# A change to a kernel

A Trainium2 kernel in raw Bass for eight cores. Each change is traced through the code before it is run; then its result is given, and at the end why.

## The inputs

From the reference program:

~~~python
kernel_name = 'mk_xattn_ffn_d1_seqx_r2_7c7620'
~~~

The reference program's inputs, by name, type and shape, before any split over the cores:

~~~text
x: float32 [4, 2048, 512]
ctx_1024: float32 [4, 77, 512]
fside_Bx16xSxS2_0: float32 [4, 16, 2048, 77]
L0_xattn_wq_w: float32 [512, 512]
L0_xattn_wk_w: float32 [512, 512]
L0_xattn_wv_w: float32 [512, 512]
L0_xattn_proj_w: float32 [512, 512]
L0_xattn_proj_b: float32 [512]
L0_ffn_w_fc: float32 [2048, 512]
L0_ffn_b_fc: float32 [2048]
L0_ffn_w_proj: float32 [512, 2048]
L0_ffn_b_proj: float32 [512]
~~~

## The kernel

This version passes the check below. Parts that the changes do not touch are left out, as marked.

~~~python
from contextlib import ExitStack
import numpy as np
import concourse.bass as bass
from concourse import mybir
ALU = mybir.AluOpType
ACT = mybir.ActivationFunctionType
AX_X = mybir.AxisListType.X
F32 = mybir.dt.float32
F32R = mybir.dt.float32r
BF16 = mybir.dt.bfloat16
I32 = mybir.dt.int32
CORES = 8
P = 128
HEADS = 16
EPS = 1e-5
BLOCK = 32
M_BITS = 3
EXPONENT = 0x7F800000
TINY = 2.0 ** -126
MAGIC = 1.5 * 2.0 ** (23 - M_BITS)
def at_least(eng, sem, value):
    if value > 0:
        eng.wait_ge(sem, value)
def xattn_ffn(nc, x, ctx_t, bias, wq, wk, wv, wp, proj_b, w_fc, b_fc, w_proj, b_proj, out, b_scratch):
    S, D = x.shape
    KEYS = ctx_t.shape[1]
    F = w_fc.shape[0]
    DC, FC = D // P, F // P
    HD = D // HEADS
    HG = P // HD
    G = HEADS // HG
    GK = HG * KEYS
    SC = HEADS * KEYS
    HH = HEADS // 2
    NPT = -(-GK // P)
    PR = -(-GK // NPT)
    STARTS = [min(c * PR, GK - PR) for c in range(NPT)]
    VD = HD + 1
    GV = HG * VD
    TILES = S // P
    QT = 4
    NB, XB = F // BLOCK, D // BLOCK
    B_FC, B_PROJ, B_OUT, BS = 0, F // D, F // D + 1, F // D + 2
    BR = BS * D // P
    WCH = F // D
    WCHUNKS = 2 * (F // (WCH * P))
    assert TILES == 2 * QT and G == 4 and WCH == 4 and HG * HD == P and WCHUNKS == 8
    stack = ExitStack()
    with stack:
        def sb(name, shape, dt):
            return stack.enter_context(nc.sbuf_tensor(name, shape, dt))
        def sem(name):
            return stack.enter_context(nc.semaphore(name))
        def by_block(ap, n):
            return ap.rearrange("p (n k) -> p n k", n=n)
        def spread(ap, n, k):
            return ap.unsqueeze(2).to_broadcast([P, n, k])
        ident = sb("ident", [P, P], F32)
        ident_bf = sb("ident_bf", [P, P], BF16)
        wq_hi = sb("wq_hi", [P, DC, D], F32R)
        wq_lo = sb("wq_lo", [P, DC, D], F32R)
        wp_hi = sb("wp_hi", [P, DC, D], F32R)
        wp_lo = sb("wp_lo", [P, DC, D], F32R)
        wfc_t = sb("wfc_t", [P, DC, F], BF16)
        wpj_t = sb("wpj_t", [P, FC, D], BF16)
        keys_hi = sb("keys_hi", [P, G, GK], F32R)
        keys_lo = sb("keys_lo", [P, G, GK], F32R)
        pairs = sb("pairs", [P, G * NPT * (GV + P)], F32)
        vals = pairs[:, 0:G * NPT * GV].rearrange("p (g c n) -> p g c n", g=G, c=NPT)
        prob_t = pairs[:, G * NPT * GV:].rearrange("p (g n) -> p g n", g=G)
        x_all = sb("x_all", [P, TILES, D], F32)
        pick = sb("pick", [P, BS, P], BF16)
        b_rows = sb("b_rows", [P, D], BF16)
        ctx_sb = sb("ctx_sb", [P, DC, KEYS], F32)
        v_rows = sb("v_rows", [P, HEADS, VD], F32)
        bias_in = sb("bias_in", [P, 2, SC], F32)
        xn = sb("xn", [P, QT, D], F32)
        xn_hi = sb("xn_hi", [P, DC, QT * P], F32R)
        xn_lo = sb("xn_lo", [P, DC, QT * P], F32R)
        q_hi = sb("q_hi", [P, 2, G, QT * P], F32R)
        q_lo_first = sb("q_lo_first", [P, G, QT, P], F32R)
        prob = sb("prob", [P, 2, SC], F32)
        o_rows = sb("o_rows", [P, D], F32)
        o_hi = sb("o_hi", [P, G, P], F32R)
        o_lo = sb("o_lo", [P, G, P], F32R)
# ... lines 86 to 121 left out
        psum = stack.enter_context(nc.psum_tensor("psum", [P, 8 * 512], F32))
        banks = psum[:].rearrange("p (b n) -> p b n", b=8)
        bank = [banks[:, b, :] for b in range(8)]
        TP_BANKS, AV_BANK, TO_BANK, PJ_BANK = (5, 4), 6, 4, 5
        K_BANK, V_BANK = 4, 6
        T1_BANKS = (0, 1, 2, 3, 4, 5, 6, 7)
        T3_BANKS, D_BANKS, T4_BANK = (0, 1, 0, 5) + (0,) * (TILES - 4), (4, 5), 6
        av = banks[:, AV_BANK:AV_BANK + 2, 0:2 * GV].rearrange("p b (h v) -> p b h v", v=VD)
        ident_zero, ident_ready, zeroed = sem("ident_zero"), sem("ident_ready"), sem("zeroed")
        x_loaded = [sem(f"x_loaded{t}") for t in range(TILES)]
        wq_loaded = [sem(f"wq_loaded{i}") for i in range(2)]
        wk_loaded, wv_loaded, wp_loaded = sem("wk_loaded"), sem("wv_loaded"), sem("wp_loaded")
        ctx_loaded, b_loaded = sem("ctx_loaded"), sem("b_loaded")
        b_hi_ready, b_rest_ready, b_mid_ready = sem("b_hi_ready"), sem("b_rest_ready"), sem("b_mid_ready")
        pick_steps = sem("pick_steps")
        b_lo_ready, b_stored, b_rows_ready = sem("b_lo_ready"), sem("b_stored"), sem("b_rows_ready")
        bias_loaded = [sem(f"bias_loaded{i}") for i in range(2)]
        vals_placed = sem("vals_placed")
        wq_hi_ready, wq_lo_ready = sem("wq_hi_ready"), sem("wq_lo_ready")
        wp_hi_ready, wp_lo_ready = sem("wp_hi_ready"), sem("wp_lo_ready")
        k_done, keys_hi_ready, keys_lo_ready = sem("k_done"), sem("keys_hi_ready"), sem("keys_lo_ready")
        v_done, v_rows_ready = sem("v_done"), sem("v_rows_ready")
        ln1_stats, ln1_moments, ln1_ve, ln1_rstd = sem("ln1_stats"), sem("ln1_moments"), sem("ln1_ve"), sem("ln1_rstd")
        xn_ready, t1_done, xn_hi_ready, xn_lo_ready = sem("xn_ready"), sem("t1_done"), sem("xn_hi_ready"), sem("xn_lo_ready")
        q_done, q_hi_ready, q_lo_ready = sem("q_done"), sem("q_hi_ready"), sem("q_lo_ready")
        s_done, biased, max_ready, exp_ready = sem("s_done"), sem("biased"), sem("max_ready"), sem("exp_ready")
        t2_done, prob_t_ready, av_done = sem("t2_done"), sem("prob_t_ready"), sem("av_done")
# ... lines 149 to 153 left out
        wchunk_sum, wchunk_q, wchunk_t, wchunk_out = sem("wchunk_sum"), sem("wchunk_q"), sem("wchunk_t"), sem("wchunk_out")
# ... lines 155 to 157 left out
        x_sum, xq_ready, t3_done, xq_t_ready = sem("x_sum"), sem("xq_ready"), sem("t3_done"), sem("xq_t_ready")
        u_done, gelu_ready, h_sum_pool = sem("u_done"), sem("gelu_ready"), sem("h_sum_pool")
        h_amax, h_exp, h_mag, h_sum = sem("h_amax"), sem("h_exp"), sem("h_mag"), sem("h_sum")
        hq_ready, t4_done, hq_t_ready = sem("hq_ready"), sem("t4_done"), sem("hq_t_ready")
        d_done, y_ready, y_stored = sem("d_done"), sem("y_ready"), sem("y_stored")
        Q_AT = {1: (0, 1), 2: (2, 3)}
        W_AT = {t: (t,) for t in range(TILES)}
        WQ_AT = {1: (2,), 2: (3, 4), 3: (5,), 4: (6,), 5: (7,)}
        NORM_AT = {4: (0,), 5: (1,)}
        PREP_AT = {6: (0, 1), 7: (2,)}
        WARM_UP = 48
        DVE_PARTS = [(0, 1)] * (TILES - 1) + [(0, 1, 2, 3)]
        POOL_PARTS = [(2, 3)] * (TILES - 1) + [()]
        def parts_before(parts, t, k):
            return sum(len(p) for p in parts[:t]) + parts[t].index(k)
        def chunks_before(step):
            return sum(len(c) for s, c in W_AT.items() if s < step)
        runs = []
        for c in range(NPT):
            i = STARTS[c] if c == 0 else STARTS[c - 1] + PR
            while i < STARTS[c] + PR:
                h, k = divmod(i, KEYS)
# ... lines 180 to 184 left out
        def _(sp):
            def load_x(t):
                sp.dma_start(x_all[:, t, :], x[t * P:(t + 1) * P, :]).then_inc(x_loaded[t], 16)
            def load_weight(dst, src, loaded):
                sp.dma_start(dst, src.rearrange("(r p) d -> p r d", p=P)).then_inc(loaded, 16)
            def load_b(src, first, n):
                rows = slice(first * (D // P), (first + n) * (D // P))
                sp.dma_start(b_raw[rows], src.rearrange("(r n) -> r n", n=P)).then_inc(b_loaded, 16)
            def place_b():
                sp.wait_ge(b_lo_ready, 1)
                sp.dma_start(b_scratch.rearrange("t (r n) -> r t n", n=P), b_terms).then_inc(b_stored, 16)
                sp.wait_ge(b_stored, 16)
                sp.wait_ge(zeroed, 8)
                sp.dma_start(b_rows[0:3 * BS, :], b_scratch.rearrange("t (s n) -> (t s) n", n=D)).then_inc(b_rows_ready, 16)
            def load_bias(t):
                at_least(sp, biased, 2 * (t - 1))
                sp.dma_start(bias_in[:, t % 2, :], bias[t * P:(t + 1) * P, :]).then_inc(bias_loaded[t % 2], 16)
            def load_chunk(c):
                at_least(sp, wchunk_q, c - 1)
                if c < WCHUNKS // 2:
                    src = w_fc[c * WCH * P:(c + 1) * WCH * P, :].rearrange("(r p) d -> p r d", p=P)
                    dst = hid[:, c % 2, :].rearrange("p (r d) -> p r d", r=WCH)
                else:
                    r = c - WCHUNKS // 2
                    src, dst = w_proj[r * P:(r + 1) * P, :], hid[:, c % 2, :]
                sp.dma_start(dst, src).then_inc(wchunk_loaded[c % 2], 16)
            def place_values():
                sp.wait_ge(v_rows_ready, 1)
                sp.wait_ge(zeroed, 7)
                for c, r, k, n, h in runs:
                    src = v_rows[k:k + n].rearrange("k (g h) v -> k g h v", h=HG)[:, :, h, :]
                    sp.dma_start(vals[r:r + n, :, c, h * VD:(h + 1) * VD], src).then_inc(vals_placed, 16)
            for t in range(QT):
                load_x(t)
            load_weight(ctx_sb[:], ctx_t, ctx_loaded)
            load_b(b_fc, B_FC, F // D)
            load_b(proj_b, B_PROJ, 1)
            load_b(b_proj, B_OUT, 1)
            load_weight(wk_raw, wk, wk_loaded)
            for i in range(2):
                part = slice(i * (D // 2), (i + 1) * (D // 2))
                load_weight(wq_raw[:, :, part], wq[:, part], wq_loaded[i])
            for t in range(QT, TILES):
# ... lines 228 to 239 left out
            for t in range(TILES):
                sp.wait_ge(y_ready, t + 1)
                sp.dma_start(out[t * P:(t + 1) * P, :], x_all[:, t, :]).then_inc(y_stored, 16)
            sp.wait_ge(y_stored, 16 * TILES)
        @block.gpsimd
        def _(pool):
            nc.gpsimd.memset(eps[:], EPS).then_inc(zeroed, 1)
            nc.gpsimd.memset(neg_half[:], -0.5).then_inc(zeroed, 1)
            nc.gpsimd.memset(neg_one[:], -1.0).then_inc(zeroed, 1)
            nc.gpsimd.memset(ident[:], 0.0).then_inc(ident_zero, 1)
            nc.gpsimd.memset(ident_bf[:], 0.0).then_inc(ident_zero, 1)
            pool.wait_ge(ident_zero, 2)
            for m in (ident, ident_bf):
                nc.gpsimd.affine_select(out=m[:], in_=m[:], compare_op=ALU.not_equal, fill=1.0, base=0,
                                        pattern=[[-1, P]], channel_multiplier=1).then_inc(ident_ready, 1)
            def rstd1(pair):
                tiles = slice(pair * 2, (pair + 1) * 2)
                pool.wait_ge(ln1_moments, (pair + 1) * 2)
                nc.gpsimd.tensor_tensor(ve1[:, tiles], mv1[:, tiles, 1], eps[:], ALU.add).then_inc(ln1_ve, 1)
                pool.wait_ge(ln1_ve, pair + 1)
                nc.gpsimd.tensor_tensor(rs1[:, tiles], ve1[:, tiles], neg_half[:], ALU.pow).then_inc(ln1_rstd, 1)
            def quantize_weights(c):
                w, magic = by_block(hid[:, c % 2, :], NB), spread(hmag[:, c % 2, :], NB, BLOCK)
                pool.wait_ge(wchunk_mag, c + 1)
                nc.gpsimd.tensor_tensor(w, w, magic, ALU.add).then_inc(wchunk_sum, 1)
                at_least(pool, wchunk_t, 2 * (c - 1))
                pool.wait_ge(wchunk_sum, c + 1)
                nc.gpsimd.tensor_tensor(by_block(hq[:, c % 2, :], NB), w, magic, ALU.subtract).then_inc(wchunk_q, 1)
            def place_pick():
                nc.gpsimd.memset(pick[:], 0.0).then_inc(pick_steps, 1)
                for term in range(3):
                    pool.wait_ge(pick_steps, term + 1)
                    nc.gpsimd.affine_select(out=pick[:], in_=pick[:], compare_op=ALU.not_equal, fill=1.0,
                                            base=-BS * term, pattern=[[-1, BS], [0, P]],
                                            channel_multiplier=1).then_inc(pick_steps, 1)
            def split_b():
                pool.wait_ge(b_loaded, 3 * 16)
                nc.gpsimd.tensor_copy(b_terms[:, 0, :], b_raw).then_inc(b_hi_ready, 1)
                pool.wait_ge(b_hi_ready, 1)
                nc.gpsimd.tensor_tensor(b_rest, b_raw, b_terms[:, 0, :], ALU.subtract).then_inc(b_rest_ready, 1)
                pool.wait_ge(b_rest_ready, 1)
                nc.gpsimd.tensor_copy(b_terms[:, 1, :], b_rest).then_inc(b_mid_ready, 1)
                pool.wait_ge(b_mid_ready, 1)
                nc.gpsimd.tensor_tensor(b_terms[:, 2, :], b_rest, b_terms[:, 1, :], ALU.subtract).then_inc(b_lo_ready, 1)
            def rstd2(t):
                col = slice(t, t + 1)
                pool.wait_ge(ln2_moments, t + 1)
                nc.gpsimd.tensor_tensor(ve2[:, col], mv2[:, t, 1:2], eps[:, 0:1], ALU.add).then_inc(ln2_ve, 1)
                nc.gpsimd.tensor_tensor(nm2[:, col], mv2[:, t, 0:1], neg_one[:], ALU.mult)
                pool.wait_ge(ln2_ve, t + 1)
                nc.gpsimd.tensor_tensor(rs2[:, col], ve2[:, col], neg_half[:, 0:1], ALU.pow).then_inc(ln2_rstd, 1)
                pool.wait_ge(ln2_rstd, t + 1)
                nc.gpsimd.tensor_tensor(nmr2[:, col], nm2[:, col], rs2[:, col], ALU.mult).then_inc(ln2_scales, 1)
            def quantize_x(t):
                pool.wait_ge(x_sum, t + 1)
                at_least(pool, t3_done, t - 1)
                nc.gpsimd.tensor_tensor(by_block(xq[:, t % 2, :], XB), by_block(xn2[:, t % 2, :], XB),
                                        spread(xmag[:, t % 2, :], XB, BLOCK), ALU.subtract).then_inc(xq_ready, 1)
            rstd1(0)
            rstd1(1)
            nc.gpsimd.memset(keys_hi[:].bitcast(F32), 0.0).then_inc(zeroed, 1)
            nc.gpsimd.memset(keys_lo[:].bitcast(F32), 0.0).then_inc(zeroed, 1)
            nc.gpsimd.memset(v_rows[:], 1.0).then_inc(zeroed, 1)
            nc.gpsimd.memset(vals, 0.0).then_inc(zeroed, 1)
            nc.gpsimd.memset(b_rows[:], 0.0).then_inc(zeroed, 1)
            split_b()
            place_pick()
            rstd1(2)
            rstd1(3)
            quantize_weights(0)
            pool.wait_ge(wp_hi_ready, 1)
            nc.gpsimd.tensor_tensor(wp_lo[:], wp_raw, wp_hi[:].bitcast(F32), ALU.subtract).then_inc(wp_lo_ready, 1)
            quantize_weights(1)
            for t in range(TILES):
                for s in PREP_AT.get(t, ()):
                    quantize_x(s)
                for c in WQ_AT.get(t, ()):
                    quantize_weights(c)
                if t >= 2:
                    rstd2(t - 2)
            def hidden_sums(t):
                pool.wait_ge(h_mag, t + 1)
                for k in POOL_PARTS[t]:
                    rows = by_block(hid_slot[t % 3][:, k * D:(k + 1) * D], XB)
                    nc.gpsimd.tensor_tensor(rows, rows, spread(hmag[:, t % 2, k * XB:(k + 1) * XB], XB, BLOCK),
                                            ALU.add).then_inc(h_sum_pool, 1)
            def quantize_hidden(t):
                at_least(pool, t4_done, 2 * (t - 1))
                for k in range(4):
                    if k in DVE_PARTS[t]:
                        pool.wait_ge(h_sum, parts_before(DVE_PARTS, t, k) + 1)
                    else:
                        pool.wait_ge(h_sum_pool, parts_before(POOL_PARTS, t, k) + 1)
                    part = slice(k * D, (k + 1) * D)
                    nc.gpsimd.tensor_tensor(by_block(hq[:, t % 2, part], XB), by_block(hid_slot[t % 3][:, part], XB),
                                            spread(hmag[:, t % 2, k * XB:(k + 1) * XB], XB, BLOCK),
                                            ALU.subtract).then_inc(hq_ready, 1)
# ... lines 337 to 345 left out
        def _(act):
            def evacuate_xn(t):
                act.wait_ge(t1_done, t + 1)
                at_least(act, q_done, t // QT * G)
                cols = slice(t % QT * P, (t % QT + 1) * P)
                nc.scalar.copy(xn_hi[:, :, cols], bank[T1_BANKS[t]].rearrange("p (c n) -> p c n", c=DC)
                               ).then_inc(xn_hi_ready, 1)
            def evacuate_q(half, g, b):
                act.wait_ge(q_done, half * G + g + 1)
                nc.scalar.copy(q_hi[:, half, g, :], bank[b]).then_inc(q_hi_ready, 1)
            def exponentials(t, first, groups):
                for g in range(first, first + groups):
                    act.wait_ge(max_ready, 2 * t + g // 2 + 1)
                    for h in range(g * HG, (g + 1) * HG):
                        part = prob[:, t % 2, h * KEYS:(h + 1) * KEYS]
                        last = nc.scalar.activation(part, part, ACT.Exp, bias=nmx[:, t % 2, h:h + 1])
                    last.then_inc(exp_ready, 1)
            def evacuate_probs(t, g):
                if g == 0:
                    at_least(act, av_done, 2 * t)
                act.wait_ge(t2_done, G * t + g + 1)
                nc.scalar.copy(prob_t[0:PR, g, :], bank[TP_BANKS[g % 2]][0:PR, 0:NPT * P]).then_inc(prob_t_ready, 1)
            def evacuate_o(t):
                act.wait_ge(to_done, t + 1)
                at_least(act, pj_done, t)
                nc.scalar.copy(o_hi[:].rearrange("p a b -> p (a b)"), bank[TO_BANK]).then_inc(o_hi_ready, 1)
            def evacuate_weights(c):
                for hf in range(2):
                    act.wait_ge(wchunk_t, 2 * c + hf + 1)
                    src = bank[2 + hf].bitcast(BF16)
                    if c < WCHUNKS // 2:
                        act.wait_ge(v_done, 1)
                        dst = wfc_t[:].rearrange("p k (c r m) -> p c r k m", r=WCH, m=P)[:, c, 2 * hf:2 * hf + 2]
                        src = src.rearrange("p (r k m) -> p r k m", r=2, k=DC)
                    else:
                        act.wait_ge(wp_lo_ready, 1)
                        r = c - WCHUNKS // 2
                        dst = wpj_t[:, hf * (FC // 2):(hf + 1) * (FC // 2), r * P:(r + 1) * P]
                        src = src.rearrange("p (k m) -> p k m", m=P)
                    nc.scalar.copy(dst, src).then_inc(wchunk_out, 1)
            def normalize2(t):
                act.wait_ge(ln2_scales, t + 1)
                at_least(act, xq_ready, t - 1)
                nc.scalar.activation(xn2[:, t % 2, :], x_all[:, t, :], ACT.Identity, bias=nmr2[:, t:t + 1],
                                     scale=rs2[:, t:t + 1]).then_inc(xn2_ready, 1)
            def evacuate_xq(t):
                act.wait_ge(t3_done, t + 1)
                at_least(act, u_done, 4 * (t - 1))
                nc.scalar.copy(xq_t[:, t % 2].rearrange("p a b -> p (a b)"),
                               bank[T3_BANKS[t]].bitcast(BF16)[:, 0:D]).then_inc(xq_t_ready, 1)
            def gelu(t, k):
                part = hid_slot[t % 3][:, k * D:(k + 1) * D]
                act.wait_ge(u_done, 4 * t + k + 1)
                at_least(act, hq_ready, 4 * (t - 2))
                nc.scalar.activation(part, bank[k], ACT.Gelu).then_inc(gelu_ready, 1)
            def evacuate_hq(t, hf):
                act.wait_ge(t4_done, 2 * t + hf + 1)
                at_least(act, d_done, t - 1)
                nc.scalar.copy(hq_t[:, t % 2, hf * (FC // 2):(hf + 1) * (FC // 2), :].rearrange("p a b -> p (a b)"),
                               bank[T4_BANK + hf].bitcast(BF16)).then_inc(hq_t_ready, 1)
            def upper_wq(i):
                part = slice(i * (D // 2), (i + 1) * (D // 2))
                act.wait_ge(wq_loaded[i], 16)
                nc.scalar.copy(wq_hi[:, :, part], wq_raw[:, :, part]).then_inc(wq_hi_ready, 1)
# ... lines 410 to 414 left out
            for h in range(HG):
                rows = slice(h * HD, (h + 1) * HD)
                nc.scalar.mul(keys_hi[rows, :, h * KEYS:(h + 1) * KEYS],
                              bank[K_BANK][rows, 0:GK].rearrange("p (g k) -> p g k", g=G),
                              float(HD) ** -0.5).then_inc(keys_hi_ready, 1)
            upper_wq(1)
            evacuate_q(0, 0, 0)
# ... lines 422 to 490 left out
        def _(dve):
            def moments1(pair):
                tiles = (2 * pair, 2 * pair + 1)
                for t in tiles:
                    dve.wait_ge(x_loaded[t], 16)
                    nc.vector.bn_stats(st1[:, t, :], x_all[:, t, :]).then_inc(ln1_stats, 1)
                for t in tiles:
                    dve.wait_ge(ln1_stats, t + 1)
                    nc.vector.bn_aggr(mv1[:, t, :], st1[:, t, :]).then_inc(ln1_moments, 1)
            def normalize1(t):
                dve.wait_ge(ln1_rstd, t // 2 + 1)
                at_least(dve, t1_done, t - QT + 1)
                nc.vector.tensor_scalar(xn[:, t % QT, :], x_all[:, t, :], mv1[:, t, 0:1], rs1[:, t:t + 1],
                                        ALU.subtract, ALU.mult).then_inc(xn_ready, 1)
            def lower_xn(t):
                cols = slice(t % QT * P, (t % QT + 1) * P)
                dve.wait_ge(xn_hi_ready, t + 1)
                nc.vector.tensor_tensor(xn_lo[:, :, cols], bank[T1_BANKS[t]].rearrange("p (c n) -> p c n", c=DC),
                                        xn_hi[:, :, cols].bitcast(F32), ALU.subtract).then_inc(xn_lo_ready, 1)
            def lower_wq(i):
                part = slice(i * (D // 2), (i + 1) * (D // 2))
                dve.wait_ge(wq_hi_ready, i + 1)
                nc.vector.tensor_tensor(wq_lo[:, :, part], wq_raw[:, :, part], wq_hi[:, :, part].bitcast(F32),
                                        ALU.subtract).then_inc(wq_lo_ready, 1)
            def lower_q(half, g, b):
                dve.wait_ge(q_hi_ready, half * G + g + 1)
                nc.vector.tensor_tensor(q_lo[half][:, g], bank[b].rearrange("p (t n) -> p t n", n=P),
                                        q_hi[:, half, g, :].bitcast(F32).rearrange("p (t n) -> p t n", n=P),
                                        ALU.subtract).then_inc(q_lo_ready, 1)
            def bias_added(t, hf):
                cols = slice(hf * HH * KEYS, (hf + 1) * HH * KEYS)
                dve.wait_ge(bias_loaded[t % 2], 16 * (t // 2 + 1))
                dve.wait_ge(s_done, 2 * t + hf + 1)
                at_least(dve, t2_done, G * (t - 1))
                nc.vector.tensor_tensor(prob[:, t % 2, cols].rearrange("p (g n) -> p g n", g=2),
                                        banks[:, 2 * hf:2 * hf + 2, 0:GK],
                                        bias_in[:, t % 2, cols].rearrange("p (g n) -> p g n", g=2),
                                        ALU.add).then_inc(biased, 1)
            def maxima(t, hf):
                cols = slice(hf * HH * KEYS, (hf + 1) * HH * KEYS)
                dve.wait_ge(biased, 2 * t + hf + 1)
                nc.vector.tensor_reduce(nmx[:, t % 2, hf * HH:(hf + 1) * HH],
                                        prob[:, t % 2, cols].rearrange("p (h k) -> p h k", h=HH),
                                        AX_X, ALU.max, negate=True).then_inc(max_ready, 1)
            def normalize_o(t):
                dve.wait_ge(av_done, 2 * t + 2)
                sums = rz[:].rearrange("p (b h) -> p b h", b=2)
                nc.vector.reciprocal(sums, av[:, :, :, HD]).then_inc(rz_ready, 1)
                dve.wait_ge(rz_ready, t + 1)
                at_least(dve, to_done, t)
                if t == 0:
                    dve.wait_ge(b_stored, 16)
                nc.vector.tensor_tensor(o_rows[:].rearrange("p (b h d) -> p b h d", b=2, h=HH), av[:, :, :, 0:HD],
                                        sums.unsqueeze(3).to_broadcast([P, 2, HH, HD]), ALU.mult).then_inc(o_ready, 1)
            def lower_o(t):
                dve.wait_ge(o_hi_ready, t + 1)
                nc.vector.tensor_tensor(o_lo[:].rearrange("p a b -> p (a b)"), bank[TO_BANK],
                                        o_hi[:].rearrange("p a b -> p (a b)").bitcast(F32),
                                        ALU.subtract).then_inc(o_lo_ready, 1)
            def residual(t):
                dve.wait_ge(pj_done, t + 1)
                nc.vector.tensor_tensor(x_all[:, t, :], bank[PJ_BANK], x_all[:, t, :], ALU.add).then_inc(x2_ready, 1)
            def weight_maxima(c, hf):
                half = slice(hf * (F // 2), (hf + 1) * (F // 2))
                dve.wait_ge(wchunk_loaded[c % 2], 16 * (c // 2 + 1))
                nc.vector.tensor_reduce(ham[:, hf * (NB // 2):(hf + 1) * (NB // 2)], by_block(hid[:, c % 2, half], NB // 2),
                                        AX_X, ALU.max, apply_absolute_value=True).then_inc(wchunk_amax, 1)
            def scale_weights(c):
                dve.wait_ge(wchunk_amax, 2 * c + 2)
                nc.vector.tensor_scalar(hexp, ham[:].bitcast(I32), EXPONENT, None,
                                        ALU.bitwise_and).then_inc(wchunk_exp, 1)
                dve.wait_ge(wchunk_exp, c + 1)
                at_least(dve, wchunk_q, c - 1)
                nc.vector.tensor_scalar(hmag[:, c % 2, :], ham[:], TINY, MAGIC,
                                        ALU.max, ALU.mult).then_inc(wchunk_mag, 1)
            def stats2(t):
                dve.wait_ge(x2_ready, t + 1)
                nc.vector.bn_stats(st2[:, t, :], x_all[:, t, :]).then_inc(ln2_stats, 1)
            def moments2(t):
                dve.wait_ge(ln2_stats, t + 1)
                nc.vector.bn_aggr(mv2[:, t, :], st2[:, t, :]).then_inc(ln2_moments, 1)
            def maxima_x(t):
                dve.wait_ge(xn2_ready, t + 1)
                nc.vector.tensor_reduce(xam[:, t % 2, :], by_block(xn2[:, t % 2, :], XB), AX_X, ALU.max,
                                        apply_absolute_value=True).then_inc(x_amax, 1)
            def exponents_x(t):
                dve.wait_ge(x_amax, t + 1)
                nc.vector.tensor_scalar(xex[:, t % 2, :], xam[:, t % 2, :].bitcast(I32), EXPONENT, None,
                                        ALU.bitwise_and).then_inc(x_exp, 1)
            def constants_x(t):
                dve.wait_ge(x_exp, t + 1)
                nc.vector.tensor_scalar(xmag[:, t % 2, :], xex[:, t % 2, :].bitcast(F32), TINY, MAGIC, ALU.max,
                                        ALU.mult).then_inc(x_mag, 1)
            def sums_x(t):
                dve.wait_ge(x_mag, t + 1)
                rows = by_block(xn2[:, t % 2, :], XB)
                nc.vector.tensor_tensor(rows, rows, spread(xmag[:, t % 2, :], XB, BLOCK), ALU.add).then_inc(x_sum, 1)
            def maxima_h(t, hf):
                half = slice(hf * (F // 2), (hf + 1) * (F // 2))
                dve.wait_ge(gelu_ready, 4 * t + 2 * hf + 2)
                nc.vector.tensor_reduce(ham[:, hf * (NB // 2):(hf + 1) * (NB // 2)],
                                        by_block(hid_slot[t % 3][:, half], NB // 2), AX_X, ALU.max,
                                        apply_absolute_value=True).then_inc(h_amax, 1)
            def exponents_h(t):
                dve.wait_ge(h_amax, 2 * t + 2)
                nc.vector.tensor_scalar(hexp, ham[:].bitcast(I32), EXPONENT, None,
                                        ALU.bitwise_and).then_inc(h_exp, 1)
            def constants_h(t):
                dve.wait_ge(h_exp, t + 1)
                nc.vector.tensor_scalar(hmag[:, t % 2, :], ham[:], TINY, MAGIC, ALU.max,
                                        ALU.mult).then_inc(h_mag, 1)
            def sums_h(t, k):
                dve.wait_ge(h_mag, t + 1)
                rows = by_block(hid_slot[t % 3][:, k * D:(k + 1) * D], XB)
                nc.vector.tensor_tensor(rows, rows, spread(hmag[:, t % 2, k * XB:(k + 1) * XB], XB, BLOCK),
                                        ALU.add).then_inc(h_sum, 1)
            def result(t):
                dve.wait_ge(d_done, t + 1)
                nc.vector.tensor_tensor(x_all[:, t, :], bank[D_BANKS[t % 2]], x_all[:, t, :], ALU.add).then_inc(y_ready, 1)
            for pair in range(QT // 2):
                moments1(pair)
# ... lines 612 to 699 left out
            for t in range(1, TILES + 3):
# ... lines 701 to 730 left out
                if t >= TILES:
                    result(t - 3)
        @block.tensor
        def _(pe):
            def transpose_xn(t):
                pe.wait_ge(xn_ready, t + 1)
                for c in range(DC):
                    last = nc.tensor.transpose(bank[T1_BANKS[t]][:, c * P:(c + 1) * P], xn[:, t % QT, c * P:(c + 1) * P], ident[:])
                last.then_inc(t1_done, 1)
            def queries(half, g, b):
                pe.wait_ge(xn_hi_ready, (half + 1) * QT)
                if half == 0:
                    pe.wait_ge(xn_lo_ready, g + 1)
                out_rows = slice(g * P, (g + 1) * P)
                for c in range(DC):
                    nc.tensor.matmul(bank[b], wq_hi[:, c, out_rows], xn_hi[:, c, :], start=c == 0, stop=False)
                pe.wait_ge(xn_lo_ready, (half + 1) * QT)
                for c in range(DC):
                    nc.tensor.matmul(bank[b], wq_hi[:, c, out_rows], xn_lo[:, c, :], start=False, stop=False)
                if half == 0:
                    pe.wait_ge(wq_lo_ready, g * 2 // G + 1)
                for c in range(DC):
                    last = nc.tensor.matmul(bank[b], wq_lo[:, c, out_rows], xn_hi[:, c, :], start=False, stop=c == DC - 1)
                last.then_inc(q_done, 1)
            def scores(t, hf):
                half, i = t // QT, t % QT
                rows = slice(i * P, (i + 1) * P)
                at_least(pe, biased, 2 * (t - 1) + hf + 1)
                if hf == 1:
                    at_least(pe, wchunk_out, 2 * chunks_before(t - 1))
                pe.wait_ge(q_lo_ready, 2 * G if half else 2 * hf + 2 if t == 0 else G if t < 3 else G + 2)
                for g in (2 * hf, 2 * hf + 1):
                    dst = bank[g][:, 0:GK]
                    nc.tensor.matmul(dst, q_hi[:, half, g, rows], keys_hi[:, g, :], start=True, stop=False)
                    nc.tensor.matmul(dst, q_hi[:, half, g, rows], keys_lo[:, g, :], start=False, stop=False)
                    last = nc.tensor.matmul(dst, q_lo[half][:, g, i], keys_hi[:, g, :], start=False, stop=True)
                last.then_inc(s_done, 1)
            def transpose_probs(t, g):
                pe.wait_ge(exp_ready, G * t + g + 1)
                if g == 0:
                    at_least(pe, x2_ready, t - 1)
                elif g == 1:
                    at_least(pe, o_lo_ready, t)
                else:
                    pe.wait_ge(prob_t_ready, G * t + g - 1)
                for c in range(NPT):
                    first = g * GK + STARTS[c]
                    last = nc.tensor.transpose(bank[TP_BANKS[g % 2]][0:PR, c * P:(c + 1) * P],
                                               prob[:, t % 2, first:first + PR], ident[:])
                last.then_inc(t2_done, 1)
            def products(t, g):
                if g == 0:
                    at_least(pe, o_ready, t)
                pe.wait_ge(prob_t_ready, G * t + g + 1)
                dst = bank[AV_BANK + g // 2][:, g % 2 * GV:(g % 2 + 1) * GV]
                for c in range(NPT):
                    last = nc.tensor.matmul(dst, prob_t[0:PR, g, c * P:(c + 1) * P], vals[0:PR, g, c, :],
                                            start=c == 0, stop=c == NPT - 1)
                if g % 2:
                    last.then_inc(av_done, 1)
            def transpose_o(t):
                pe.wait_ge(o_ready, t + 1)
                for g in range(G):
                    last = nc.tensor.transpose(bank[TO_BANK][:, g * P:(g + 1) * P], o_rows[:, g * P:(g + 1) * P], ident[:])
                last.then_inc(to_done, 1)
            def project_upper(t):
                pe.wait_ge(o_hi_ready, t + 1)
                at_least(pe, x2_ready, t)
                nc.tensor.matmul(bank[PJ_BANK], pick[:, B_PROJ, :], b_rows[:], start=True, stop=False)
                for g in range(G):
                    nc.tensor.matmul(bank[PJ_BANK], o_hi[:, g, :], wp_hi[:, g, :], start=False, stop=False)
                    nc.tensor.matmul(bank[PJ_BANK], o_hi[:, g, :], wp_lo[:, g, :], start=False, stop=False)
            def project_lower(t):
                pe.wait_ge(o_lo_ready, t + 1)
                for g in range(G):
                    last = nc.tensor.matmul(bank[PJ_BANK], o_lo[:, g, :], wp_hi[:, g, :], start=False, stop=g == G - 1)
                last.then_inc(pj_done, 1)
            def transpose_weights(c):
                pe.wait_ge(wchunk_q, c + 1)
                for hf in range(2):
                    at_least(pe, wchunk_out, 2 * (c - 1) + hf + 1)
                    for i in range(FC // 2):
                        m = hf * (FC // 2) + i
                        last = nc.tensor.transpose(bank[2 + hf].bitcast(BF16)[:, i * P:(i + 1) * P],
                                                   hq[:, c % 2, m * P:(m + 1) * P], ident_bf[:])
                    last.then_inc(wchunk_t, 1)
            def transpose_xq(t):
                pe.wait_ge(xq_ready, t + 1)
                if t >= 2:
                    pe.wait_ge(xq_t_ready, t)
                    if T3_BANKS[t] == 0:
                        pe.wait_ge(gelu_ready, 4 * (t - 1) + 1)
                    else:
                        pe.wait_ge(x2_ready, TILES)
                for c in range(DC):
                    last = nc.tensor.transpose(bank[T3_BANKS[t]].bitcast(BF16)[:, c * P:(c + 1) * P],
                                               xq[:, t % 2, c * P:(c + 1) * P], ident_bf[:])
                last.then_inc(t3_done, 1)
            def hidden(t, k):
                at_least(pe, gelu_ready, 4 * (t - 1) + k + 1)
                nc.tensor.matmul(bank[k], pick[:, B_FC + k, :], b_rows[:], start=True, stop=False)
                for c in range(DC):
                    last = nc.tensor.matmul(bank[k], xq_t[:, t % 2, c, :], wfc_t[:, c, k * D:(k + 1) * D],
                                            start=False, stop=c == DC - 1)
                last.then_inc(u_done, 1)
            def transpose_hq(t, hf):
                pe.wait_ge(hq_ready, 4 * t + 2 * hf + 2)
                at_least(pe, hq_t_ready, 2 * (t - 1) + hf + 1)
                for i in range(FC // 2):
                    m = hf * (FC // 2) + i
                    last = nc.tensor.transpose(bank[T4_BANK + hf].bitcast(BF16)[:, i * P:(i + 1) * P],
                                               hq[:, t % 2, m * P:(m + 1) * P], ident_bf[:])
                last.then_inc(t4_done, 1)
            def second_product(t, hf):
                if hf == 0:
                    at_least(pe, y_ready, t - 1)
                    nc.tensor.matmul(bank[D_BANKS[t % 2]], pick[:, B_OUT, :], b_rows[:], start=True, stop=False)
                pe.wait_ge(hq_t_ready, 2 * t + hf + 1)
                for c in range(hf * (FC // 2), (hf + 1) * (FC // 2)):
                    last = nc.tensor.matmul(bank[D_BANKS[t % 2]], hq_t[:, t % 2, c, :], wpj_t[:, c, :],
                                            start=False, stop=c == FC - 1)
                if hf == 1:
                    last.then_inc(d_done, 1)
            pe.wait_ge(ident_ready, 2)
            for i in range(WARM_UP):
                nc.tensor.transpose(bank[V_BANK].bitcast(BF16)[:, 0:P], ident_bf[:], ident_bf[:])
            for t in range(QT):
                transpose_xn(t)
            pe.wait_ge(ctx_loaded, 16)
            pe.wait_ge(wk_loaded, 16)
            for g in range(G):
                for c in range(DC):
                    last = nc.tensor.matmul(bank[K_BANK][:, g * KEYS:(g + 1) * KEYS], wk_raw[:, c, g * P:(g + 1) * P],
                                            ctx_sb[:, c, :], start=c == 0, stop=c == DC - 1)
            last.then_inc(k_done, 1)
# ... lines 866 to 869 left out
            for c in range(DC):
                last = nc.tensor.matmul(bank[V_BANK][0:KEYS, :], ctx_sb[:, c, :], wv_raw[:, c, :],
                                        start=c == 0, stop=c == DC - 1)
            last.then_inc(v_done, 1)
# ... lines 874 to 890 left out
            for t in range(TILES):
                if t >= 1:
                    if t + 1 < TILES:
                        scores(t + 1, 0)
                        transpose_probs(t, 0)
                if t == 0:
                    pe.wait_ge(vals_placed, 16 * len(runs))
                    pe.wait_ge(xn_lo_ready, TILES)
                elif t + 1 < TILES:
                    scores(t + 1, 1)
                    transpose_probs(t, 1)
                else:
                    pe.wait_ge(biased, 2 * TILES)
                    pe.wait_ge(wchunk_out, 2 * (WCHUNKS - 1))
                    pe.wait_ge(xq_t_ready, 1)
                    hidden(0, 0)
                    transpose_probs(t, 0)
                    hidden(0, 1)
                    transpose_probs(t, 1)
                    hidden(0, 2)
                    hidden(0, 3)
                products(t, 0)
                if t == 0:
                    products(t, 1)
                transpose_probs(t, 2)
                transpose_probs(t, 3)
                if t >= 1:
                    products(t, 1)
                products(t, 2)
                products(t, 3)
                if t + 1 < TILES:
                    pe.wait_ge(biased, 2 * (t + 2))
                else:
                    pe.wait_ge(gelu_ready, 4)
                    transpose_xq(1)
                for g in Q_AT.get(t, ()):
                    queries(1, g, g % 2)
                for c in W_AT.get(t, ()):
                    transpose_weights(c)
                if t >= 1:
                    pe.wait_ge(wp_lo_ready, 1)
                    pe.wait_ge(b_rows_ready, 16)
                    pe.wait_ge(pick_steps, 4)
                    project_upper(t - 1)
                    project_lower(t - 1)
                if t == TILES - 2:
                    transpose_xq(0)
                transpose_o(t)
            for t in range(1, TILES + 2):
                if t == 2:
                    transpose_hq(0, 0)
                    transpose_hq(0, 1)
                if t < TILES:
                    pe.wait_ge(xq_t_ready, t + 1)
                    hidden(t, 0)
                    hidden(t, 1)
                if 2 < t < TILES:
                    transpose_hq(t - 2, 0)
                if t < TILES:
                    if t == 1:
                        project_upper(TILES - 1)
                        project_lower(TILES - 1)
                        transpose_xq(t + 1)
                        pe.wait_ge(wchunk_out, 2 * WCHUNKS)
                    hidden(t, 2)
                    hidden(t, 3)
                if t > 2:
                    transpose_hq(t - 2, 1)
                if 1 < t < TILES - 1:
                    transpose_xq(t + 1)
                if t >= 2:
                    second_product(t - 2, 0)
                if t in (TILES - 1, TILES):
                    transpose_hq(t - 1, 0)
                if t >= 2:
                    second_product(t - 2, 1)
def build_program(shapes):
    nc = bass.Bass("TRN2", target_bir_lowering=False)
    args = [nc.dram_tensor(name, shape, F32, kind="ExternalInput").ap() for name, shape in shapes]
    out = nc.dram_tensor("out", shapes[0][1], F32, kind="ExternalOutput").ap()
    (terms,), (hidden_terms,) = shapes[7][1], shapes[9][1]
    b_scratch = nc.dram_tensor("b_scratch", (3, hidden_terms + 2 * terms), BF16, kind="Internal").ap()
    xattn_ffn(nc, *args, out, b_scratch)
    return nc
def kernel(x, ctx_1024, fside_Bx16xSxS2_0, L0_xattn_wq_w, L0_xattn_wk_w, L0_xattn_wv_w, L0_xattn_proj_w,
# ... lines 976 to 979 left out
    parts = CORES // batches
    rows = length // parts
    whole = {"wq": np.asarray(L0_xattn_wq_w).T, "wk": np.asarray(L0_xattn_wk_w).T,
             "wv": np.asarray(L0_xattn_wv_w).T, "wp": np.asarray(L0_xattn_proj_w).T,
# ... lines 984 to 987 left out
    for core in range(CORES):
        b, part = core // parts, slice(core % parts * rows, (core % parts + 1) * rows)
        maps.append({"x": np.ascontiguousarray(x[b, part]), "ctx_t": np.ascontiguousarray(ctx[b].T),
                     "bias": np.ascontiguousarray(bias[b, :, part].transpose(1, 0, 2).reshape(rows, -1)), **whole})
    order = ["x", "ctx_t", "bias", "wq", "wk", "wv", "wp", "proj_b", "w_fc", "b_fc", "w_proj", "b_proj"]
    nc = build_program([(name, maps[0][name].shape) for name in order])
# ... lines 994 to 996 left out
~~~

## The check

Each version is built for the chip and then run in the instruction-level simulator with its race detector on. The run must end, and the outputs must be finite and agree with the reference within bounds. A version can fail by a data race, a semaphore race, a deadlock, NaN or inf, wrong values, a read of memory that it has not written, or a refusal by the build. The simulator fills memory that was never written with NaN and refuses most reads of bytes that still belong to an earlier tile.

## Change 1, to the kernel above

~~~diff
--- before.py
+++ after.py
@@ -69,8 +69,8 @@
         vals = pairs[:, 0:G * NPT * GV].rearrange("p (g c n) -> p g c n", g=G, c=NPT)
         prob_t = pairs[:, G * NPT * GV:].rearrange("p (g n) -> p g n", g=G)
         x_all = sb("x_all", [P, TILES, D], F32)
-        pick = sb("pick", [P, BS, P], BF16)
-        b_rows = sb("b_rows", [P, D], BF16)
+        ones = sb("ones", [P, P], BF16)
+        b_rows = sb("b_rows", [P, 2, D], BF16)
         ctx_sb = sb("ctx_sb", [P, DC, KEYS], F32)
         v_rows = sb("v_rows", [P, HEADS, VD], F32)
         bias_in = sb("bias_in", [P, 2, SC], F32)
@@ -133,7 +133,7 @@
         wk_loaded, wv_loaded, wp_loaded = sem("wk_loaded"), sem("wv_loaded"), sem("wp_loaded")
         ctx_loaded, b_loaded = sem("ctx_loaded"), sem("b_loaded")
         b_hi_ready, b_rest_ready, b_mid_ready = sem("b_hi_ready"), sem("b_rest_ready"), sem("b_mid_ready")
-        pick_steps = sem("pick_steps")
+        ones_ready = sem("ones_ready")
         b_lo_ready, b_stored, b_rows_ready = sem("b_lo_ready"), sem("b_stored"), sem("b_rows_ready")
         bias_loaded = [sem(f"bias_loaded{i}") for i in range(2)]
         vals_placed = sem("vals_placed")
@@ -195,7 +195,9 @@
                 sp.dma_start(b_scratch.rearrange("t (r n) -> r t n", n=P), b_terms).then_inc(b_stored, 16)
                 sp.wait_ge(b_stored, 16)
                 sp.wait_ge(zeroed, 8)
-                sp.dma_start(b_rows[0:3 * BS, :], b_scratch.rearrange("t (s n) -> (t s) n", n=D)).then_inc(b_rows_ready, 16)
+                slots = [(k, 0, B_FC + k) for k in range(F // D)] + [(0, 1, B_PROJ), (1, 1, B_OUT)]
+                for i, side, k in slots:
+                    sp.dma_start(b_rows[i * HD:i * HD + 3, side, :], b_scratch[:, k * D:(k + 1) * D]).then_inc(b_rows_ready, 16)
             def load_bias(t):
                 at_least(sp, biased, 2 * (t - 1))
                 sp.dma_start(bias_in[:, t % 2, :], bias[t * P:(t + 1) * P, :]).then_inc(bias_loaded[t % 2], 16)
@@ -265,13 +267,6 @@
                 at_least(pool, wchunk_t, 2 * (c - 1))
                 pool.wait_ge(wchunk_sum, c + 1)
                 nc.gpsimd.tensor_tensor(by_block(hq[:, c % 2, :], NB), w, magic, ALU.subtract).then_inc(wchunk_q, 1)
-            def place_pick():
-                nc.gpsimd.memset(pick[:], 0.0).then_inc(pick_steps, 1)
-                for term in range(3):
-                    pool.wait_ge(pick_steps, term + 1)
-                    nc.gpsimd.affine_select(out=pick[:], in_=pick[:], compare_op=ALU.not_equal, fill=1.0,
-                                            base=-BS * term, pattern=[[-1, BS], [0, P]],
-                                            channel_multiplier=1).then_inc(pick_steps, 1)
             def split_b():
                 pool.wait_ge(b_loaded, 3 * 16)
                 nc.gpsimd.tensor_copy(b_terms[:, 0, :], b_raw).then_inc(b_hi_ready, 1)
@@ -302,8 +297,8 @@
             nc.gpsimd.memset(v_rows[:], 1.0).then_inc(zeroed, 1)
             nc.gpsimd.memset(vals, 0.0).then_inc(zeroed, 1)
             nc.gpsimd.memset(b_rows[:], 0.0).then_inc(zeroed, 1)
+            nc.gpsimd.memset(ones[:], 1.0).then_inc(ones_ready, 1)
             split_b()
-            place_pick()
             rstd1(2)
             rstd1(3)
             quantize_weights(0)
@@ -793,10 +788,14 @@
                 for g in range(G):
                     last = nc.tensor.transpose(bank[TO_BANK][:, g * P:(g + 1) * P], o_rows[:, g * P:(g + 1) * P], ident[:])
                 last.then_inc(to_done, 1)
+            def start_bias(dst, i, side):
+                rows = slice(i * HD, (i + 1) * HD)
+                nc.tensor.matmul(dst, ones[rows, :], b_rows[rows, side, :], start=True, stop=False,
+                                 tile_position=(i * HD, 0))
             def project_upper(t):
                 pe.wait_ge(o_hi_ready, t + 1)
                 at_least(pe, x2_ready, t)
-                nc.tensor.matmul(bank[PJ_BANK], pick[:, B_PROJ, :], b_rows[:], start=True, stop=False)
+                start_bias(bank[PJ_BANK], 0, 1)
                 for g in range(G):
                     nc.tensor.matmul(bank[PJ_BANK], o_hi[:, g, :], wp_hi[:, g, :], start=False, stop=False)
                     nc.tensor.matmul(bank[PJ_BANK], o_hi[:, g, :], wp_lo[:, g, :], start=False, stop=False)
@@ -826,9 +825,14 @@
                     last = nc.tensor.transpose(bank[T3_BANKS[t]].bitcast(BF16)[:, c * P:(c + 1) * P],
                                                xq[:, t % 2, c * P:(c + 1) * P], ident_bf[:])
                 last.then_inc(t3_done, 1)
+            def start_hidden(t, ks=range(4)):
+                at_least(pe, gelu_ready, 4 * t)
+                for k in ks:
+                    start_bias(bank[k], k, 0)
+            def start_second(t):
+                at_least(pe, y_ready, t - 1)
+                start_bias(bank[D_BANKS[t % 2]], 1, 1)
             def hidden(t, k):
-                at_least(pe, gelu_ready, 4 * (t - 1) + k + 1)
-                nc.tensor.matmul(bank[k], pick[:, B_FC + k, :], b_rows[:], start=True, stop=False)
                 for c in range(DC):
                     last = nc.tensor.matmul(bank[k], xq_t[:, t % 2, c, :], wfc_t[:, c, k * D:(k + 1) * D],
                                             start=False, stop=c == DC - 1)
@@ -842,9 +846,6 @@
                                                hq[:, t % 2, m * P:(m + 1) * P], ident_bf[:])
                 last.then_inc(t4_done, 1)
             def second_product(t, hf):
-                if hf == 0:
-                    at_least(pe, y_ready, t - 1)
-                    nc.tensor.matmul(bank[D_BANKS[t % 2]], pick[:, B_OUT, :], b_rows[:], start=True, stop=False)
                 pe.wait_ge(hq_t_ready, 2 * t + hf + 1)
                 for c in range(hf * (FC // 2), (hf + 1) * (FC // 2)):
                     last = nc.tensor.matmul(bank[D_BANKS[t % 2]], hq_t[:, t % 2, c, :], wpj_t[:, c, :],
@@ -903,6 +904,7 @@
                     pe.wait_ge(biased, 2 * TILES)
                     pe.wait_ge(wchunk_out, 2 * (WCHUNKS - 1))
                     pe.wait_ge(xq_t_ready, 1)
+                    start_hidden(0)
                     hidden(0, 0)
                     transpose_probs(t, 0)
                     hidden(0, 1)
@@ -929,8 +931,8 @@
                     transpose_weights(c)
                 if t >= 1:
                     pe.wait_ge(wp_lo_ready, 1)
-                    pe.wait_ge(b_rows_ready, 16)
-                    pe.wait_ge(pick_steps, 4)
+                    pe.wait_ge(b_rows_ready, 6 * 16)
+                    pe.wait_ge(ones_ready, 1)
                     project_upper(t - 1)
                     project_lower(t - 1)
                 if t == TILES - 2:
@@ -942,6 +944,10 @@
                     transpose_hq(0, 1)
                 if t < TILES:
                     pe.wait_ge(xq_t_ready, t + 1)
+                    start_hidden(t, range(2) if t == 1 else range(4))
+                if t > 2:
+                    start_second(t - 2)
+                if t < TILES:
                     hidden(t, 0)
                     hidden(t, 1)
                 if 2 < t < TILES:
@@ -952,12 +958,15 @@
                         project_lower(TILES - 1)
                         transpose_xq(t + 1)
                         pe.wait_ge(wchunk_out, 2 * WCHUNKS)
+                        start_hidden(t, range(2, 4))
                     hidden(t, 2)
                     hidden(t, 3)
                 if t > 2:
                     transpose_hq(t - 2, 1)
                 if 1 < t < TILES - 1:
                     transpose_xq(t + 1)
+                if t == 2:
+                    start_second(0)
                 if t >= 2:
                     second_product(t - 2, 0)
                 if t in (TILES - 1, TILES):
~~~

### Trace

1. Hunks in order.
   - SBUF: `pick` [P, BS, P] is replaced by `ones` [P, P]; `b_rows` grows to [P, 2, D].
   - Semaphore: `pick_steps` is replaced by `ones_ready`.
   - SP: one DMA of 3*BS rows becomes six DMAs of 3 rows into `b_rows[i*HD : i*HD+3, side, :]`, all on `b_rows_ready`.
   - Pool: `place_pick` and its call go; a memset of `ones` comes after the memset of `b_rows`.
   - PE: `start_bias` is new, a matmul over 32 partitions with `tile_position=(i*HD, 0)`; `project_upper` uses it on bank 5.
   - PE: `start_hidden` and `start_second` are new; the bias matmuls and waits leave `hidden` and `second_product`.
   - PE loops: calls to the starters are placed; waits become `b_rows_ready` 96 and `ones_ready` 1.

2. Sizes. A bank is 512 fp32 and D fills it, so D = 512, DC = 4; WCH = 4 gives F = 2048, FC = 16; HD = 32, BS = 6. Per partition, `pick` + `b_rows` was 1536 + 1024 = 2560 bytes; now 256 + 2048 = 2304. SBUF use falls.

3. Six DMAs. `slots` is (0,0,0), (1,0,1), (2,0,2), (3,0,3), (0,1,4), (1,1,5). The source `b_scratch[:, k*512:(k+1)*512]` is [3, 512] of a (3, 3072) tensor and the last slice ends at 3072. Destinations are rows 0:3, 32:35, 64:67, 96:99 on side 0, and 0:3, 32:35 on side 1. Each is [3, 512] bf16 on both sides and none overlap. Values: `load_b` puts b_fc at slots 0 to 3, proj_b at 4, b_proj at 5; these match B_FC, B_PROJ and B_OUT.

4. Who writes the other rows? The matmul reads 32 rows but the DMAs write 3. `memset(b_rows[:], 0.0)` covers both sides and is the eighth `zeroed` increment (eps, neg_half, neg_one, keys_hi, keys_lo, v_rows, vals, b_rows). SP keeps `sp.wait_ge(zeroed, 8)`, so zeroes precede data. The new memset increments `ones_ready`, not `zeroed`, so the count of 8 still means what it did.

5. Can `b_rows_ready` at 96 be met early? Six DMAs of 16 each total exactly 96, so the wait needs every increment. The Trainium skill's DMA page warns that intermediate values on a shared semaphore prove nothing; only the total is awaited here. The wait sits at the first trip with `t >= 1`, before `project_upper(0)`; `start_hidden(0)` runs at t = 7 and all other starts follow on the same queue. `ones_ready` is covered by the same place.

6. Is the matmul legal? `ones[rows, :]` is [32, 128] bf16 as the stationary operand and `b_rows[rows, side, :]` is [32, 512] bf16 moving; the output is one fp32 bank from partition 0. The skill's TensorE page requires row positions equal to the operands' start partition at 0, 32, 64 or 96 and column equal to the output's start; i*32 with i up to 3, and 0, agree. The sum is 3 bias terms plus 29 zeros times one: the same value `pick` selected.

7. Row tiles and PSUM. The skill's PSUM page says different row tiles must not write one bank at once. `start_hidden` writes banks 0, 1, 2, 3 from row tiles 0, 1, 2, 3; `start_second` writes bank 4 or 5 from tile 1. Neighbouring starts from different row tiles never share a bank. The next write to each bank is a 128-row matmul, which needs the start's row group as well, and the TensorE page has matmuls start and complete in program order. M = 128, so `start=True` clears and sets bits on all quadrants and the full bank.

8. Does anything disturb an open bank between its start and its last product?
   - t = 7 of the first loop: `start_hidden(0)` opens banks 0 to 3. `transpose_probs(7, 0)` and `(7, 1)` go to banks 5 and 4. `hidden(0, 0..3)` closes all four before `transpose_xq(1)` (bank 1) and `transpose_weights(7)` (banks 2, 3), which come after `pe.wait_ge(gelu_ready, 4)`.
   - Second loop, t = 1: `start_hidden(1, range(2))` opens 0 and 1 only; both close before `transpose_xq(2)` on bank 0. Banks 2 and 3 open only after `wchunk_out` 16.
   - t = 2: `transpose_xq(3)` goes to bank 5, and `start_second(0)` opens bank 4 after it.
   - t = 3: `start_second(1)` opens bank 5, after `xq_t_ready` 4 shows that tile 3 was copied out. `transpose_xq(4)` uses bank 0 after `hidden(3, 0)`; `transpose_hq` uses 6 and 7.
   - t = 9: `start_second(7)` on bank 5, `transpose_hq(7, 1)` on bank 7, then the product.

   No start is overwritten.

9. Are readers finished before each start? `start_hidden(t)` waits `gelu_ready` 4t, which covers all four `gelu(t-1, k)` reads; the former wait was 4(t-1)+k+1, at most 4t. For t = 0 the wait is empty, but `biased` 16, `wchunk_out` 14 and `xq_t_ready` 1 precede it, covering the scores, weight chunks 0 to 6 and `evacuate_xq(0)`. For t = 1, `xq_t_ready` 2 covers bank 1. For t ≥ 2, bank 0's transpose is covered by `xq_t_ready` t+1. `start_second(t)` waits `y_ready` t-1, so `result(t-2)` has read that bank. Bank 4 at its first use: `project_upper(7)` and `project_lower(7)` awaited `o_hi_ready` 8 and `o_lo_ready` 8, both readers of TO_BANK.

10. Can the earlier waits deadlock? At trips t = 3 to 7, `gelu_ready` 4t is now awaited before `transpose_hq(t-2, 0)`, where before only 4(t-1)+2 was needed by that point. `gelu(t-1, 3)` needs `u_done` 4t, issued in trip t-1, and `hq_ready` 4(t-3). The danger is ACT placing `evacuate_hq(t-2, 0)` ahead of `gelu(t-1, 3)`. At t = 3 that is `evacuate_hq(1, 0)` ahead of `gelu(2, 3)`. The ACT loop is left out, so this cannot be closed from its text. PE supplies `t4_done` for tile t-3 during trip t-1, beside `hidden(t-1)`; an ACT order following PE's would have no cycle.

11. The same question for `y_ready`. At trip t, `start_second(t-2)` needs `result(t-4)`; its `d_done` t-3 came in PE trip t-2. The printed tail of the DVE loop has `result(t-3)` in trip t for t ≥ 8, so `result(4)` would by that spacing fall in DVE trip 7, and PE trip 8 awaits `y_ready` 5. A cycle needs DVE work that depends on PE work behind that wait, such as `hidden(t)`, queued before `result(t-4)`. The middle of that loop is left out; the printed spacing gives a full trip of slack. At t = 9, `y_ready` 6 needs `result(5)`, printed in trip 8, with `d_done` 6 from PE trip 7.

12. Removed waits. `hidden` lost its gelu wait, but every `hidden(t, k)` is preceded by a start covering its k: (0..3) at t = 0, (0,1) and (2,3) at t = 1, all four for t = 2 to 7. `second_product(t, 0)` is preceded by `start_second(t)` for tiles 0 to 7: tile 0 at t = 2, then tiles 1 to 7 at t = 3 to 9. No printed use of `pick` or `pick_steps` remains.

13. Weighing. Values, initialisation, PSUM ownership and semaphore totals all close on printed lines. The riskiest new accesses are the early starts into banks 0 to 3, closed by `at_least(pe, gelu_ready, 4 * t)` with `xq_t_ready` t+1. What remains is a possible cycle with the unprinted ACT and DVE orders, which nothing printed shows, and the builder's treatment of `tile_position`. The forecast is a pass.

Verdict before the run: it passes the check (chance of passing: 82 in 100).

### Result

The version passed the check. It also gave the right result on a Trainium2 chip.

## Why change 1 passed

A near version failed with a data race:

~~~text
PsumBankConflict: PSUM bank conflict (core 0): PE WRITE(psum) and the earlier Activation READ(psum) both use PSUM bank 2, partitions 0-31, and nothing orders them: the earlier instruction is Activation instruction #215 and engine PE is only synchronized with Activation instructions through #214.
Prior Instruction I-747 : ACT TensorCopy out=[dt.bfloat16@wpj_t_set+384:[[8192, 128], [512, 8], [1, 128]]] in=[dt.bfloat16@psum_set+2048:[[8192, 128], [1, 1024]]]  update:S[wchunk_out]++1
[cut]
~~~

From that version to this one:

~~~diff
--- before.py
+++ after.py
@@ -826,7 +826,7 @@
                                                xq[:, t % 2, c * P:(c + 1) * P], ident_bf[:])
                 last.then_inc(t3_done, 1)
-            def start_hidden(t):
+            def start_hidden(t, ks=range(4)):
                 at_least(pe, gelu_ready, 4 * t)
-                for k in range(4):
+                for k in ks:
                     start_bias(bank[k], k, 0)
             def start_second(t):
@@ -945,5 +945,5 @@
                 if t < TILES:
                     pe.wait_ge(xq_t_ready, t + 1)
-                    start_hidden(t)
+                    start_hidden(t, range(2) if t == 1 else range(4))
                 if t > 2:
                     start_second(t - 2)
@@ -959,4 +959,5 @@
                         transpose_xq(t + 1)
                         pe.wait_ge(wchunk_out, 2 * WCHUNKS)
+                        start_hidden(t, range(2, 4))
                     hidden(t, 2)
                     hidden(t, 3)
~~~

The place most easily broken is the early bias start of tile 1 in banks 2 and 3. In the last trip of the first loop, `transpose_weights(7)` puts the last weight chunk in those banks, after `pe.wait_ge(gelu_ready, 4)`. ACT then copies it out in `evacuate_weights(7)`. The gelu count of 4 was already met before that chunk was transposed, so `at_least(pe, gelu_ready, 4 * t)` at t = 1 orders nothing against the copy.

The near version started all four banks there. The message names the pair: a PE write and ACT instruction #215, a read of bank 2. That instruction writes `wpj_t_set+384`, which is r = 3, chunk 7, and updates `wchunk_out`; PE was synchronized only through #214.

This version starts `range(2)` there and calls `start_hidden(t, range(2, 4))` after `pe.wait_ge(wchunk_out, 2 * WCHUNKS)`, a count of 16 that includes both copies of chunk 7. In the kernel before the change, the bias matmuls for these banks sat in `hidden(1, 2)` and `hidden(1, 3)`, behind the same wait.

The rule comes from the message, and the PSUM page of the Trainium skill agrees: two engines on one bank and quadrant must be ordered, as the chip does not arbitrate. The near version on a chip: not run.

The trace in hindsight. The forecast was right. One sentence of step 13 is false: it says the early starts into banks 0 to 3 are closed by the gelu count with `xq_t_ready` t+1, but the near version had both of those waits at t = 1 and still raced in bank 2. The other steps hold. Step 8 decided it with "Banks 2 and 3 open only after `wchunk_out` 16": eight chunks with two copies each give 16, and chunk 7's halves are counts 15 and 16. Step 9's cover of "weight chunks 0 to 6" by 14 fits t = 0, before chunk 7 is transposed.

Steps 10 and 11 rested on the left-out ACT and DVE loops; step 10 stayed open and step 11 relied on extending the printed spacing. The passing run settles both: no deadlock. The doubt in step 13 about `tile_position` is settled by the same run for the build and by the right chip result for the hardware.

To carry over. When the first matmul into a PSUM bank is moved earlier, check for each bank separately that the waits before its new place cover that bank's last reader; here, at t = 1, the gelu count covered bank 0 and `xq_t_ready` 2 covered bank 1, last read by `evacuate_xq(1)`, but neither covered banks 2 and 3.
